# A change to a kernel

A Trainium2 kernel in raw Bass. Each change is traced through the code before it is run; then its result is given, and at the end why.

## The inputs

The reference program's inputs, by name, type and shape:

~~~text
L0_attn_x: float32 [8, 512, 256]
L0_attn_wq: float32 [64, 256]
L0_attn_wk: float32 [64, 256]
L0_attn_wv: float32 [64, 256]
L0_attn_wo: float32 [256, 64]
L0_ffn_gate_w: float32 [8, 256]
L0_ffn_wg: float32 [8, 256, 352]
L0_ffn_wu: float32 [8, 256, 352]
L0_ffn_wd: float32 [8, 352, 256]
L0_ffn_swg: float32 [256, 704]
L0_ffn_swu: float32 [256, 704]
L0_ffn_swd: float32 [704, 256]
L1_attn_Wq: float32 [256, 256]
L1_attn_bq: float32 [256]
L1_attn_Wk: float32 [256, 256]
L1_attn_bk: float32 [256]
L1_attn_Wv: float32 [256, 256]
L1_attn_bv: float32 [256]
L1_attn_Wp: float32 [256, 256]
L1_attn_bp: float32 [256]
L1_ffn_W1: float32 [8, 256, 1024]
L1_ffn_W2: float32 [8, 1024, 256]
L1_ffn_Wg: float32 [256, 8]
L1_ffn_bg: float32 [8]
~~~

## The kernel

This version passes the check below. Parts that the changes do not touch are left out, as marked.

~~~python
import itertools
from contextlib import ExitStack
import concourse.bass as bass
from concourse import mybir
F32 = mybir.dt.float32
F32R = mybir.dt.float32r
BF16 = mybir.dt.bfloat16
I32 = mybir.dt.int32
ALU = mybir.AluOpType
ACT = mybir.ActivationFunctionType
AX = mybir.AxisListType
P = 128
B, N, E = 8, 512, 256
TPB = N // P
NT = B * TPB
EC = E // P
D0 = 64
NX = 8
TOP = (2, 1)
INTER = 352
SI = 704
HID = 1024
NBLK = (NT * TOP[0] + NX - 1, NT * TOP[1] + NX - 1)
NBLK0, NBLK1 = NBLK
H, DH = 16, 16
G = 4
NG = H // G
ROWS_H = 3 * DH
ROWS_S, ROWS_T = 2 * ROWS_H, 2 * ROWS_H + 4
SLOTS = 4
EPS = 1e-5
MASKED = -3.0e38
DC = 3
IC = [P, P, INTER - 2 * P]
SC = [P] * 5 + [SI - 5 * P]
NC = len(SC)
HC = HID // P
CH = 4
BEGIN, LEAD, LAST_STAGE = (0, 1, 2, 4, 6, 8, 10, 12), 10, 10
BM = B - 2
MIX_STEPS = LEAD + NC * BM + 2
ROUTED_AT = BEGIN[-1] + LAST_STAGE + 1
NU = B * NG
PRE = 4 * NG
AGAIN_AT, VALUES_AT = 6, 10
FIRST_STEP = -PRE - 10
TURN_AT = (-11, 43)
EARLY_B = 5
EARLY = (EARLY_B * N - NX * (P - 1)) // P
GATE_AT = [PRE * b + (46 if b in (EARLY_B - 1, B - 1) else 50) for b in range(B)]
PICK_AT = [range(at + 2, at + 4) for at in GATE_AT]
RANKS_AT = [at + 4 for at in GATE_AT]
PLACES_AT = [range(at + 5, at + 7) if b == EARLY_B - 1 else range(at + 5, at + 8) for b, at in enumerate(GATE_AT)]
for b in (B - 2, B - 1):
    PICK_AT[b], RANKS_AT[b], PLACES_AT[b] = [GATE_AT[b] + 1], GATE_AT[b] + 2, [GATE_AT[b] + 3]
LIST_AT = [range(PLACES_AT[EARLY_B - 1][-1] + 1, PLACES_AT[EARLY_B - 1][-1] + 4), PLACES_AT[-1]]
LISTED_AT = [at[-1] for at in LIST_AT]
ROWS_AT = [130, 131, 134, 137, 140, 143, 146, 150, 154, 159, 161, 163]
UP_AT = ROWS_AT[1:] + [165]
DOWN_AT = [135, 138, 141, 144, 147, 152, 156, 160, 162, 164, 166, 168]
LATE_AT = LISTED_AT[1] + 9
ROWS_AT += [LATE_AT - 1] + [LATE_AT + 2 * k for k in range(NBLK1 - EARLY - 1)]
UP_AT += [LATE_AT + 2 * k for k in range(NBLK1 - EARLY)]
DOWN_AT += [LATE_AT + 2 * k + 3 for k in range(NBLK1 - EARLY)]
PIECES_AT = [[LISTED_AT[0] + 1 + n for n in range(EARLY_B * TPB // CH)],
             [LISTED_AT[1] + 1 + n // 2 for n in range(NT // CH)]]
FETCH_AT = [PIECES_AT[0][-1] + 2 + k for k in range(3)] + [at - 4 for at in ROWS_AT[3:EARLY]]
FETCH_AT += [max(at - 4, PIECES_AT[1][-1] + 2) for at in ROWS_AT[EARLY:]]
LAST_STEP = DOWN_AT[-1] + 3
LATER_AT, LATER_END = (-24, -22, -20, -18, -10, -6, -5, -4, -3, -2, -1, 0), 1
def due(step, k):
    return [b for b in range(B) if BEGIN[b] + k == step]
def chunk(step, k):
    n = step - LEAD - k
    return [divmod(n, NC)] if 0 <= n < NC * BM else []
def unit(step, first, n):
    u, i = divmod(step - first, 4)
    return [(u, i)] if 0 <= u < NU and i < n else []
def batch(step, first, n=1):
    b, i = divmod(step - first, PRE)
    return [(b, i)] if 0 <= b < B and i < n else []
def spread(step, at):
    return [(b, n) for n, first in enumerate(at) for b, _ in batch(step, first)]
def qk_due(step):
    return spread(step, (-9, -7, -1, 1))
def v_due(step):
    return spread(step, (-8, -2, 0, 4))
def residual_due(step):
    return spread(step, (29, 35))
def blocks_at(step, at, behind=0):
    return [k for k in range(NBLK1) if at[k] + behind == step]
def piece(step, behind=0):
    return [(i, n) for i in range(2) for n, at in enumerate(PIECES_AT[i]) if at + behind == step]
def later(step, behind=0):
    at = (LATER_AT + (LATER_END,))[behind:]
    return [(BM + n // NC, n % NC) for n in range(len(LATER_AT)) if at[n] == step]
def window(i):
    return max(i - 1, 0) * P, min(i + 2, TPB) * P
def norm_numbers():
    number = {}
    for step in range(MIX_STEPS):
        for k, norm in ((7, 1), (0, 0)):
            for b in due(step, k):
                number[norm, b] = len(number)
    for step in range(FIRST_STEP, LAST_STEP):
        for first, norm in ((36, 3), (-15, 2)):
            for b, _ in batch(step, first):
                number[norm, b] = len(number)
    return number
NORM = norm_numbers()
def build(nc, a, out):
    ctx = ExitStack()
    with ctx:
        def sb(name, shape, dt=F32):
            return ctx.enter_context(nc.sbuf_tensor(name, shape, dt))
        def sem(name):
            return ctx.enter_context(nc.semaphore(name))
        X = sb("X", [P, NT, E])
        ARENA = 32768
        arena_at = nc.sbuf_base
        arena = sb("arena", [P, ARENA])
        def over(name, word, shape, dt):
            return nc.alloc_sbuf_tensor_at(name, shape, dt, offset=arena_at + 4 * word)
# ... lines 124 to 130 left out
        before = sb("before", [P, P])
# ... lines 132 to 159 left out
        normed = [nc.dram_tensor(f"normed{l}", [NT * P, E], F32, kind="Internal").ap() for l in range(2)]
        resid = nc.dram_tensor("resid", [NT * P, E], F32, kind="Internal").ap()
        results = nc.dram_tensor("results", [NBLK0 * P, E], F32, kind="Internal").ap()
        strips = nc.dram_tensor("strips", [2, 2, H // 2, 3, DH, N], F32, kind="Internal").ap()
        psum = ctx.enter_context(nc.psum_tensor("psum", [P, 8, 512], F32))
        def carve(t, at, *shape):
            n = 1
            for s in shape:
                n *= s
            v = t[:, at:at + n]
            names = "abcd"[:len(shape)]
            if len(shape) > 1:
                v = v.rearrange(f"p ({' '.join(names)}) -> p {' '.join(names)}",
                                **{k: s for k, s in zip(names, shape)})
            return v
# ... lines 175 to 198 left out
        PAD = 2 * NT * P
# ... lines 200 to 237 left out
        heads = lambda v: v.rearrange("p (h d) -> p h d", d=DH)
        scale = (3.0 / D0) ** 0.5
        ident_made, iota_made, rows_made, consts_made = (
            sem(n) for n in ("ident_made", "iota_made", "rows_made", "consts_made"))
# ... lines 242 to 269 left out
        (pads_zeroed, key_pads_made, pads_made, moe_added, bias_added, v_made, hi_made, lo_made, maxima_placed,
         mx_made, maxima_made, p_exped, p_masked, less_made, shift_made, oT_made, rec_made, o_made, oT2_made, proj_added) = (
            sem(n) for n in (
                "pads_zeroed", "key_pads_made", "pads_made", "moe_added", "bias_added", "v_made", "hi_made", "lo_made",
                "maxima_placed", "mx_made", "maxima_made", "p_exped", "p_masked", "less_made", "shift_made", "oT_made", "rec_made",
                "o_made", "oT2_made", "proj_added"))
        aTs_read, pieces_read, count_made, masks_zeroed, token_step = (
            sem(n) for n in ("aTs_read", "pieces_read", "count_made", "masks_zeroed", "token_step"))
        block = ctx.enter_context(nc.Block())
        done, bank_of, in_bank = {}, {}, {}
        fills = [0] * 8
        def emptied(kind, *k):
# ... lines 282 to 295 left out
            if kind == "out":
                b, h = k
                return a_added, 2 * b + h + 1
            if kind == "up":
                b, c, u = k
                return (sil_made, aTs_made)[u], b * NC + c + 1
            if kind == "y":
                return s_added, k[0] + 1
            if kind == "counts":
                return route_step, SLOTS_AT
            if kind == "invert":
                return tokens_made, 1
            if kind == "ranks":
                return counted, k[0] + 1
            if kind == "list":
                return tokens_listed, k[0] + 1
            if kind == "rows":
                l, b = k
                return xsT_made[l], b + 1
            if kind == "up0":
                b, u = k
                return (sil0_made, hsil_made)[u], b + 1
            if kind == "h0":
                return aT0_made, k[0] + 1
            if kind == "down0":
                return y_made[0], k[0] + 1
            if kind == "scores":
                u, i, hd = k
                return mx_made, (u * TPB + i) * G + hd + 1
            if kind == "again":
                u, j, hd = k
                return p_exped, (u * TPB + j) * 2 + hd // 2 + 1
            if kind == "maxima":
                return maxima_placed, G // 2 * (k[0] + 1)
            if kind == "values":
                return oT_made, k[0] + 1
            if kind == "o":
                return o_made, k[0] + 1
            if kind == "qk":
                return lo_made, qk_number(*k) + 1
            if kind == "v":
                b, t = k
                return v_made, TPB * b + t + 1
            if kind == "project":
                b, c = k
                return oT2_made, 2 * b + c + 1
            if kind == "residual":
                b, half = k
                return proj_added, 2 * b + half + 1
            if kind == "up1":
                return h_made, k[0] + 1
            if kind == "down1":
                return y_made[1], k[0] + 1
            raise KeyError(kind)
        def fill(e, key, bk):
            if bk in in_bank:
                e.wait_ge(*emptied(*in_bank[bk]))
            fills[bk] += 1
            in_bank[bk], bank_of[key], done[key] = key, bk, (bank_full[bk], fills[bk])
        turns = {}
        def next_of(ring):
            n = turns.get(ring, 0)
            turns[ring] = n + 1
            return ring[n % len(ring)]
        def qk_number(b, c, i):
            return 4 * b + 2 * c + i
        PLACED, KEPT = 3, 3
        H_RING = ((2, 3), (4, 5))
        def a_ring(s):
            return (6, 7) if s >= LEAD else (6, 7, 0, 1, 2, 3, 4, 5)
        LIST_BANK, LIST_UNITS = (2, 3), range((LISTED_AT[0] + 2) // 4, (PIECES_AT[0][-1] + 1) // 4 + 1)
        AGAIN = (3, 4)
        Y_BANKS, LATER_Y, LATER_RING = (0, 1), (2, 5), ((0, 1), (3, 4))
        def m_ring(s):
            return (5, 6, 7) if s > LATER_END else (6, 7)
        def pT(u, j):
            return pT_slots[(u * TPB + j) % 5]
        def s_ring(u):
            return (0, 1) if u in (0, *LIST_UNITS) else (0, 1, 2)
        def xn_slot(norm, b):
            return NORM[norm, b] % 2
        def norm_number(norm, b):
            return NORM[norm, b] - 2 * B
        def wait_stored(e, norm, b):
            n = NORM[norm, b]
            before_it = [k for k, m in NORM.items() if m < n and m % 2 == n % 2 and k[0] in (1, 3)]
            if before_it and before_it[-1][0] == 3:
                e.wait_ge(tokens_kept[before_it[-1][1]], 16 * 2)
            elif before_it:
                e.wait_ge(normed_kept[n % 2], 16 * len(before_it))
        HOT_AT, SLOTS_AT, SLOT_AT, EXPERT_AT = 17, 33, 39, 42
        COUNTS_STEP, PIECES_STEP = 5, 13
        ROUTE_AT, INVERT_AT = 2048, 0
        V_NAMES = ("lg", "sc", "eq", "cand", "hot0", "hot1", "tot", "incl")
        route_tiles = {n: carve(work, ROUTE_AT + 256 * i, NT, NX) for i, n in enumerate(V_NAMES)}
        hot_r = [carve(work, INVERT_AT + i * CH * P // 2, CH * P // 2).bitcast(BF16)
                 .rearrange("p (t r) -> p t r", t=CH) for i in range(4)]
        HOT_B = CH * 3 * NBLK0 // 2
        hot_b = [carve(work, INVERT_AT + 4 * CH * P // 2 + i * HOT_B, HOT_B).bitcast(BF16)
                 .rearrange("p (t k b) -> p t k b", t=CH, k=3) for i in range(4)]
        def pe_turn_batch(e, norm, b, ring, halves=range(EC)):
            s = xn_slot(norm, b)
            e.wait_ge(xn_made, NORM[norm, b] + 1)
            for c in halves:
                bk = next_of(ring)
                fill(e, ("turn", norm, b, c), bk)
                for t in range(TPB):
                    m = e.transpose(psum[:, bk, t * P:(t + 1) * P], xn[:, s, t, c * P:(c + 1) * P], ident[:, :])
                m.then_inc(bank_full[bk], 1)
        def pe_gate(e, l, b, src, norm, ring):
            e.wait_ge(xnT_act, NORM[norm, b] + 1)
            e.wait_ge(xnT_dve, NORM[norm, b] + 1)
            bk = next_of(ring)
            fill(e, ("gate", l, b), bk)
            for t in range(TPB):
                for c in range(EC):
                    m = e.matmul(psum[:, bk, t * NX:(t + 1) * NX], src[:, c, t * P:(t + 1) * P], w_gate[:, l, c, :],
                                 start=(c == 0), stop=(c == EC - 1))
            m.then_inc(bank_full[bk], 1)
# ... lines 415 to 433 left out
        def pe_energy(e, b, ring):
            bk = next_of(ring)
            fill(e, ("energy", b), bk)
            e.wait_ge(kv_made, b + 1)
            for t in range(TPB):
                m = e.matmul(psum[0:D0, bk, 0:D0], kv_sb[:, b % 2, t, D0:2 * D0], kv_sb[:, b % 2, t, 0:D0],
                             start=(t == 0), stop=(t == TPB - 1))
            m.then_inc(bank_full[bk], 1)
        def pe_fold(e, b, ring):
            bk = next_of(ring)
            fill(e, ("fold", b), bk)
            e.wait_ge(en_made, b + 1)
            e.matmul(psum[0:D0, bk, 0:E], en_sb[0:D0, b % 2, :], w_o, start=True, stop=True).then_inc(bank_full[bk], 1)
        def pe_out0(e, b, ring):
            e.wait_ge(ew_made, b + 1)
            e.wait_ge(q_made, b + 1)
            for h in range(TPB // 2):
                bk = next_of(ring)
                fill(e, ("out", b, h), bk)
                for u in range(2):
                    t = 2 * h + u
                    m = e.matmul(psum[:, bk, u * E:(u + 1) * E], qT_sb[0:D0, b % 4, t * P:(t + 1) * P],
                                 ew_sb[0:D0, b % 2, :], start=True, stop=True)
                m.then_inc(bank_full[bk], 1)
# ... lines 458 to 481 left out
        def pe_shared_down(e, b, c, banks):
# ... lines 483 to 487 left out
            for t in range(TPB):
                m = e.matmul(psum[:, banks[t // 2], (t % 2) * E:(t % 2 + 1) * E], aT_s[0:w, q, t * P:(t + 1) * P], sdn[0:w, c, :],
                             start=(c == 0 and t % 2 == 0), stop=(c == NC - 1 and t % 2 == 1), skip_group_check=True)
                if c == NC - 1 and t % 2 == 1:
                    m.then_inc(bank_full[banks[t // 2]], 1)
                elif c < NC - 1 and t == TPB - 1:
                    m.then_inc(aTs_read, 1)
        def pe_counts(e, ring):
            bk = next_of(ring)
            fill(e, ("counts",), bk)
            e.wait_ge(route_step, HOT_AT)
            flat = route_tiles["eq"].rearrange("p t x -> p (t x)")
            e.matmul(psum[:, bk, 0:256], before[:, :], flat, start=True, stop=True)
            e.matmul(psum[:, bk, 256:512], ones[:, :], flat, start=True, stop=True).then_inc(bank_full[bk], 1)
        def pe_piece(e, n, ring):
# ... lines 503 to 508 left out
            for t in range(CH):
                m = e.matmul(psum[:, bk, 0:3 * NBLK0], hot_r[n % 4][:, t, :],
                             hot_b[n % 4][:, t, :, :].rearrange("p k b -> p (k b)"),
                             start=(n == 0 and t == 0), stop=(n == last and t == CH - 1))
            if n == last:
                m.then_inc(bank_full[bk], 1)
            else:
                m.then_inc(pieces_read, 1)
        def pe_mix(e):
# ... lines 518 to 546 left out
        def pe_turn_rows(e, l, b, xs, bk):
            fill(e, ("rows", l, b), bk)
            e.wait_ge(rows_got[b % 3], 16 * (b // 3 + 1 + (ROWS_BEFORE[b % 3] if l else 0)))
            for c in range(EC):
                m = e.transpose(psum[:, bk, c * P:(c + 1) * P], xs[:, b % 3, c * P:(c + 1) * P], ident[:, :])
            m.then_inc(bank_full[bk], 1)
        ROWS_BEFORE = [len(range(i, NBLK0, 3)) for i in range(3)]
# ... lines 554 to 635 left out
        def pe_maxima(e, u, ring):
            bk = next_of(ring)
            fill(e, ("maxima", u), bk)
            e.wait_ge(maxima_made, 2 * (u + 1))
            for t in range(TPB):
                m = e.transpose(psum[0:32 + G, bk, t * P:(t + 1) * P],
                                max_parts[:, t, :, :].rearrange("p a r -> p (a r)")[:, 0:32 + G].bitcast(F32), ident[:, :])
            m.then_inc(bank_full[bk], 1)
        def pe_values(e, u, ring):
            b, g = divmod(u, NG)
            bk = next_of(ring)
            fill(e, ("values", u), bk)
            for j in range(TPB):
                lo, hi = window(j)
                e.wait_ge(v_made, TPB * b + j + 1)
                e.wait_ge(p_masked, u * TPB + j + 1)
                for hh in range(G):
                    m = e.matmul(psum[32 * hh:32 * hh + 32, bk, lo:hi], v32[:, b % 2, j, G * g + hh, :],
                                 pT(u, j)[:, hh, 0:hi - lo], start=(j == 0), stop=(j == TPB - 1), skip_group_check=True)
            m.then_inc(bank_full[bk], 1)
        def pe_out_rows(e, u, ring):
            bk = next_of(ring)
            fill(e, ("o", u), bk)
            e.wait_ge(oT_made, u + 1)
            for t in range(TPB):
                m = e.transpose(psum[:, bk, t * P:(t + 1) * P], oT[:, t * P:(t + 1) * P], ident[:, :])
            m.then_inc(bank_full[bk], 1)
# ... lines 663 to 676 left out
        def pe_v(e, b, t, ring):
            xs = NORM[2, b] % 2
            bk = next_of(ring)
            fill(e, ("v", b, t), bk)
            for k in range(EC):
                m = e.matmul(psum[:, bk, 0:E], xnT[:, xs, k, t * P:(t + 1) * P], w_qkv[:, k, 2 * E:3 * E],
                             start=(k == 0), stop=(k == EC - 1))
            m.then_inc(bank_full[bk], 1)
        def pe_project(e, b, c, ring):
            bk = next_of(ring)
            fill(e, ("project", b, c), bk)
            e.wait_ge(o_made, NG * (b + 1))
            for t in range(TPB):
                m = e.transpose(psum[:, bk, t * P:(t + 1) * P], o[:, t, c * P:(c + 1) * P], ident[:, :])
            m.then_inc(bank_full[bk], 1)
        def pe_residual(e, b, half, t, ring):
            if t == 0:
                fill(e, ("residual", b, half), next_of(ring))
                e.wait_ge(oT2_made, 2 * (b + 1))
            bk = bank_of["residual", b, half]
            at = (2 * half + t) * P
            for c in range(EC):
                m = e.matmul(psum[:, bk, t * E:(t + 1) * E], oT2[:, c, at:at + P], w_p[:, c, :],
                             start=(c == 0), stop=(c == EC - 1))
            if t == 1:
                m.then_inc(bank_full[bk], 1)
        def pe_ranks(e, b, ring):
            bk = next_of(ring)
            fill(e, ("ranks", b), bk)
            n = TPB * NX
            e.wait_ge(picked, b + 1)
            e.matmul(psum[:, bk, 0:n], before[:, :], chosen[:, :, 1:], start=True, stop=False, skip_group_check=True)
            m = e.matmul(psum[:, bk, 0:n], ones[:, :], sums[:, :, 0:TPB], start=False, stop=True, skip_group_check=True)
            if b in (EARLY_B - 1, B - 1):
                m = e.matmul(psum[:, bk, n:n + NX], ones[:, :], sums[:, :, TPB], start=False, stop=True,
                             skip_group_check=True)
            m.then_inc(bank_full[bk], 1)
# ... lines 714 to 727 left out
        def pe_up1(e, k):
            e.wait_ge(xsT_made[1], k + 1)
            e.wait_ge(w1_got[k % 2], 16 * (k // 2 + 1))
            for u in range(2):
                fill(e, ("up1", k, u), u)
                for q in range(N // P):
                    at = u * N + q * P
                    for c in range(EC):
                        m = e.matmul(psum[:, u, q * P:(q + 1) * P], w1_now[k % 2][:, c, at:at + P],
                                     xsT1[:, k % 2, c * P:(c + 1) * P], start=(c == 0), stop=(c == EC - 1))
                m.then_inc(bank_full[u], 1)
        def pe_down1(e, k, ring):
            bk = next_of(ring)
            fill(e, ("down1", k), bk)
            e.wait_ge(h_made, k + 1)
            e.wait_ge(w2_got[k % 2], 16 * (k // 2 + 1))
            for c in range(HC):
                m = e.matmul(psum[:, bk, 0:E], hT1[:, k % 2, c * P:(c + 1) * P], w2_now[k % 2][:, c, :],
                             start=(c == 0), stop=(c == HC - 1))
            m.then_inc(bank_full[bk], 1)
        def pe_attention(e):
            for s in range(FIRST_STEP, LAST_STEP):
                ring = m_ring(s)
                for half in range(2):
# ... lines 752 to 762 left out
                    if half == 0:
                        for u, _ in unit(s, 4, 1):
                            pe_maxima(e, u, ring)
                    else:
                        for u, _ in unit(s, VALUES_AT, 1):
                            pe_values(e, u, ring)
                        for u, _ in unit(s, VALUES_AT + 3, 1):
                            pe_out_rows(e, u, ring)
                        for b, t in v_due(s):
# ... lines 772 to 793 left out
        def _(e):
            pe_mix(e)
            pe_experts0(e)
            pe_attention(e)
        def keep_normed(e, l, b):
            norm = (1, 3)[l]
            s = xn_slot(norm, b)
            e.wait_ge(xn_made, NORM[norm, b] + 1)
            e.dma_start(normed[l].rearrange("(b t p) c -> p b t c", p=P, t=TPB)[:, b, :, :],
                        xn[:, s, :, :]).then_inc(tokens_kept[b] if l else normed_kept[s], 16)
        def keep_residual(e, b):
            e.wait_ge(proj_added, 2 * (b + 1))
            e.dma_start(resid.rearrange("(b t p) c -> p b t c", p=P, t=TPB)[:, b, :, :],
                        X[:, b * TPB:(b + 1) * TPB, :]).then_inc(tokens_kept[b], 16)
        def act_turned(e, norm, b, dst):
            e.wait_ge(*done["turn", norm, b, 0])
            e.activation(dst, psum[:, bank_of["turn", norm, b, 0], :], ACT.Copy).then_inc(xnT_act, 1)
        def xnT_free(e, norm, b):
            before_it = [k for k, n in NORM.items() if n == NORM[norm, b] - 2]
            if norm == 0 and b >= 2:
                e.wait_ge(*done["q0", b - 2])
            if norm in (2, 3) and before_it[0][0] == 2:
                e.wait_ge(*done["v", before_it[0][1], TPB - 1])
                e.wait_ge(*done["qk", before_it[0][1], EC - 1, 1])
            if norm in (2, 3) and before_it[0][0] == 3:
                e.wait_ge(*done["gate", 1, before_it[0][1]])
        def act_mix(e):
# ... lines 821 to 828 left out
            for s in range(MIX_STEPS):
                for b in due(s, 9):
                    act_turned(e, 1, b, xnT_all[:, b, 0, :])
                for b in due(s, 5):
# ... lines 833 to 835 left out
                    e.activation(ew_sb[0:D0, b % 2, :], psum[0:D0, bank_of["fold", b], 0:E], ACT.Copy,
                                 scale=scale).then_inc(ew_made, 1)
                for b in due(s, 4):
                    if b >= 2:
# ... lines 840 to 853 left out
                if s == ROUTED_AT:
                    e.wait_ge(route_step, 2)
                    e.activation(route_tiles["sc"], route_tiles["lg"], ACT.Exp).then_inc(exp_made, 1)
        def act_silu(e, b, c):
            n = b * NC + c
            if n >= 2:
                e.wait_ge(aTs_made, n - 1)
            e.wait_ge(*done["up", b, c, 0])
            at = SC[c] if c == NC - 1 else 0
            e.activation(sil[0:SC[c], n % 2, :], psum[at:at + SC[c], bank_of["up", b, c, 0], :],
                         ACT.Silu).then_inc(sil_made, 1)
        def act_turned_rows(e, l, b, xsT):
            if b >= 2:
                e.wait_ge(*done["up0" if l == 0 else "up1", b - 2, 1])
            e.wait_ge(*done["rows", l, b])
            e.activation(xsT[:, b % 2, :], psum[:, bank_of["rows", l, b], 0:E], ACT.Copy).then_inc(xsT_made[l], 1)
# ... lines 870 to 882 left out
        def act_attention(e):
# ... lines 884 to 886 left out
            for s in range(FIRST_STEP, LAST_STEP):
                for k in blocks_at(s, ROWS_AT, 1):
                    act_turned_rows(e, 1, k, xsT1)
                for k in blocks_at(s, UP_AT, 1):
                    act_hidden1(e, k)
                for u, j in unit(s, AGAIN_AT, 4):
                    act_exp(e, u, j, 0)
                for norm, first in ((2, TURN_AT[0]), (3, TURN_AT[1])):
                    for b, _ in batch(s, first):
                        xnT_free(e, norm, b)
                        act_turned(e, norm, b, xnT[:, NORM[norm, b] % 2, 0, :])
                for u, _ in unit(s, VALUES_AT + 1, 1):
                    if u > 0:
                        e.wait_ge(*done["o", u - 1])
                    e.wait_ge(*done["values", u])
                    e.activation(oT, psum[:, bank_of["values", u], :], ACT.Copy).then_inc(oT_made, 1)
                for u, j in unit(s, AGAIN_AT, 4):
                    act_exp(e, u, j, 1)
                for b, t in qk_due(s):
# ... lines 906 to 908 left out
                for b, _ in batch(s, 28):
                    act_projected(e, b, 0)
                    act_projected(e, b, 1)
                for first, norm in ((-14, 2), (37, 3)):
                    for b, i in batch(s, first, 2):
                        act_norm(e, norm, b, (2 * i, 2 * i + 1))
                        if norm == 3 and b >= B - 2 and i == 1:
                            keep_residual(e, b)
                            keep_normed(e, 1, b)
                for b, c in later(s):
                    act_silu(e, b, c)
        def act_norm(e, norm, b, tiles):
            n, s = NORM[norm, b], xn_slot(norm, b)
            if tiles[0] == 0:
                e.wait_ge(shift_made, norm_number(norm, b) + 1)
                last = [k for k, m in NORM.items() if m == n - 2][0]
                e.wait_ge(*done["turn", *last, EC - 1])
                wait_stored(e, norm, b)
            for t in tiles:
                i = b * TPB + t
                m = e.activation(xn[:, s, t, :], X[:, i, :], ACT.Identity, bias=shift[:, i:i + 1], scale=rstd[:, i:i + 1])
            if tiles[-1] == TPB - 1:
                m.then_inc(xn_made, 1)
        def act_exp(e, u, j, half):
            w = window(j)[1] - window(j)[0]
            if half == 0 and u == 0 and j == 0:
                e.wait_ge(moe_added, 2 * TPB)
            n = u * TPB + j
            if half == 0 and n >= 5:
                e.wait_ge(*done["values", (n - 5) // TPB])
            bk = bank_of["again", u, j, 2 * half]
            for i in range(2):
                e.wait_ge(*done["again", u, j, 2 * half + i])
            if w > 2 * P:
                src = psum[:, bk:bk + 2, 0:w]
            else:
                src = psum[:, bk, :].rearrange("p (h n) -> p h n", h=2)
            e.activation(pT(u, j)[:, 2 * half:2 * half + 2, 0:w], src, ACT.Exp, scale=1.0 / E ** 0.5).then_inc(p_exped, 1)
        def act_place_maxima(e, u):
            if u >= SLOTS:
                e.wait_ge(*done["again", u - SLOTS, TPB - 1, G - 1])
            e.wait_ge(*done["maxima", u])
            for half in range(G // 2):
                e.activation(qT[ROWS_S:ROWS_T, u % SLOTS, half, :], psum[32 * half:32 * half + G, bank_of["maxima", u], :],
                             ACT.Copy).then_inc(maxima_placed, 1)
        def act_projected(e, b, c):
            if c == 0 and b > 0:
                e.wait_ge(*done["residual", b - 1, 1])
            e.wait_ge(*done["project", b, c])
            e.activation(oT2[:, c, :], psum[:, bank_of["project", b, c], :], ACT.Copy).then_inc(oT2_made, 1)
        def act_high(e, b, c, i):
            if EC * b + c > 0:
                e.wait_ge(strips_kept[i], 16 * KEPT * (EC * b + c))
            if qk_number(b, c, i) == 0:
                e.wait_ge(bias_loaded, 16 * 4)
            e.wait_ge(*done["qk", b, c, i])
            e.activation(hi[:, i, :], psum[:, bank_of["qk", b, c, i], :], ACT.Identity,
                         bias=b_qk[:, i, c:c + 1]).then_inc(hi_made, 1)
        def act_hidden1(e, k):
            if k >= 2:
                e.wait_ge(*done["down1", k - 2])
            e.wait_ge(*done["up1", k, 1])
            e.activation(hT1[:, k % 2, :], psum[:, 0:2, :].rearrange("p a n -> p (a n)"),
                         ACT.Gelu_apprx_tanh).then_inc(h_made, 1)
        @block.scalar
        def _(e):
            act_mix(e)
            act_experts0(e)
            act_attention(e)
        n_stats = [0]
        def dve_stats(e, t):
            n = n_stats[0]
            n_stats[0] += 1
            e.bn_stats(stats[:, t % (2 * TPB), :], X[:, t, :]).then_inc(stats_made, 1)
        def dve_scale(e, norm, b):
            ts = range(b * TPB, (b + 1) * TPB)
            n = NORM[norm, b]
            e.wait_ge(stats_made, n_stats[0])
            for t in ts:
                m = e.bn_aggr(mv[:, t, :], stats[:, t % (2 * TPB), :])
            m.then_inc(mv_made, 1)
            e.wait_ge(mv_made, n + 1)
            s = slice(b * TPB, (b + 1) * TPB)
            if norm >= 2:
                e.tensor_scalar(less[:, s], mv[:, s, 0], -1.0, None, ALU.mult).then_inc(less_made, 1)
            e.tensor_scalar(veps[:, s], mv[:, s, 1], EPS, None, ALU.add).then_inc(veps_made, 1)
# ... lines 995 to 1007 left out
        def dve_turned(e, norm, b, dst):
            e.wait_ge(*done["turn", norm, b, 1])
            e.tensor_copy(dst, psum[:, bank_of["turn", norm, b, 1], :]).then_inc(xnT_dve, 1)
        def dve_gate(e, b):
            e.wait_ge(*done["gate", 0, b])
            e.tensor_copy(logits[:, b * TPB:(b + 1) * TPB, :],
                          psum[:, bank_of["gate", 0, b], 0:TPB * NX].rearrange("p (t x) -> p t x", x=NX)
                          ).then_inc(logits_made, 1)
        def dve_consts(e):
            e.wait_ge(iota_made, 1)
            e.tensor_copy(count[:, :], iota_i[:, :]).then_inc(count_made, 1)
            e.wait_ge(rows_made, 1)
            e.tensor_copy(row_no[:, :], token_of[:, 0, 0:1])
            e.memset(restart[:, :, :], 1.0).then_inc(count_made, 1)
            e.wait_ge(count_made, 2)
            e.memset(restart[:, :, 0:1], 0.0)
            e.tensor_scalar(blk_first[:, :], blk_no[:, 0:NT], float(P), None, ALU.mult)
            e.tensor_scalar(descending[:, :], blk_no[:, 0:NX], -1.0, float(NX), ALU.mult, ALU.add).then_inc(consts_made, 1)
        def dve_mix(e):
            dve_consts(e)
            finder = dve_find(e)
            for s in range(MIX_STEPS):
# ... lines 1030 to 1067 left out
                if s >= ROUTED_AT:
                    for _ in range(4 if s < ROUTED_AT + 12 else 2):
                        next(finder, None)
            for _ in finder:
                pass
        def dve_hidden(e, b, c):
            n, w = b * NC + c, SC[c]
            if n >= 3:
                b3, c3 = divmod(n - 3, NC)
                if c3 == NC - 1:
                    e.wait_ge(*done["y", b3, 1])
                else:
                    e.wait_ge(aTs_read, b3 * (NC - 1) + c3 + 1)
            e.wait_ge(sil_made, n + 1)
            e.wait_ge(*done["up", b, c, 1])
            e.tensor_tensor(aT_s[0:w, n % 3, :], sil[0:w, n % 2, :], psum[0:w, bank_of["up", b, c, 1], :],
                            ALU.mult).then_inc(aTs_made, 1)
        def dve_shared_add(e, b, banks):
            t0 = b * TPB
            for i in range(2):
                e.wait_ge(*done["y", b, i])
            rows = X[:, t0:t0 + TPB, :].rearrange("p (a t) c -> p a (t c)", a=2)
            for i in range(2):
                m = e.tensor_tensor(rows[:, i, :], rows[:, i, :], psum[:, banks[i], :], ALU.add)
            m.then_inc(s_added, 1)
        n_route = [0]
        def dve_route(e):
            top, nblk, at = TOP[0], NBLK0, ROUTE_AT
            v = route_tiles
            sm = lambda i: small[:, i, :]
            wide = lambda s: s.rearrange("p (t o) -> p t o", o=1).broadcast_to([P, NT, NX])
            each = lambda s: s.rearrange("p (o x) -> p o x", o=1).broadcast_to([P, NT, NX])
            def then(instruction):
                n_route[0] += 1
                instruction.then_inc(route_step, 1)
                e.wait_ge(route_step, n_route[0])
# ... lines 1104 to 1106 left out
            yield
            then(e.tensor_tensor(v["lg"], logits[:, :, :], wide(sm(0)), ALU.subtract))
            yield
            e.wait_ge(exp_made, 1)
# ... lines 1111 to 1113 left out
            yield
            then(e.tensor_tensor(v["sc"], v["sc"], wide(sm(2)), ALU.mult))
            yield
            for j in range(top):
                hot = v[f"hot{j}"]
                then(e.tensor_reduce(sm(3 + j), v["sc"], AX.X, ALU.max))
                yield
                then(e.tensor_tensor(v["eq"], v["sc"], wide(sm(3 + j)), ALU.is_equal))
                yield
                then(e.tensor_tensor(v["cand"], v["eq"], each(descending[:, :]), ALU.mult))
# ... lines 1124 to 1200 left out
        def dve_invert(e):
            part = small[:, 0:4, :]
            for i in range(2):
                e.wait_ge(normed_kept[i], 16 * sum(n % 2 == i for (m, _), n in NORM.items() if m == 1))
            for j in range(TOP[0]):
                ints = [part[:, i, :].bitcast(I32) for i in range(2)]
# ... lines 1207 to 1240 left out
        def dve_find(e):
            yield from dve_route(e)
            yield from dve_invert(e)
        n_picks = [0]
        def dve_link(e, instruction):
            n_picks[0] += 1
            n = n_picks[0]
            instruction.then_inc(pick_step, 1)
            yield
            e.wait_ge(pick_step, n)
        def dve_no_tokens(e):
            e.memset(jump[:, NX - 1:NX], float(PAD))
            e.memset(max_parts[:, :, :, :].bitcast(F32), 0.0)
            e.memset(chosen[:, :, 0:1], 0.0)
            e.memset(restart1, 1.0).then_inc(so_far_made, 1)
            e.wait_ge(so_far_made, 1)
            e.memset(restart1.rearrange("p (x t) -> p x t", x=NX)[:, :, 0:1], 0.0).then_inc(so_far_made, 1)
# ... lines 1258 to 1318 left out
        def dve_list_piece(e, i, n):
# ... lines 1320 to 1328 left out
            if m >= 2:
                e.wait_ge(ones_read, m - 1 if i == 0 else max(m - 2, len(PIECES_AT[0]) - 1))
            e.tensor_tensor(one_r[m % 2], repeat(count[:, :]), spread(places[:, 0, ts], P), ALU.is_equal)
            e.tensor_tensor(one, repeat(block_row[:, 0:w]), spread(places[:, 1, ts], w), ALU.is_equal).then_inc(one_hot_made, 1)
# ... lines 1333 to 1350 left out
        def dve_result(e, k):
            if k >= 3:
                e.wait_ge(out_kept[k % 3], 16 * (k // 3))
            e.wait_ge(xrow_got[k % 4], 16 * (k // 4 + 1))
            e.wait_ge(*done["down1", k])
            e.tensor_tensor(y1[:, k % 3, :], psum[:, bank_of["down1", k], 0:E], xr1[:, k % 4, :],
                            ALU.add).then_inc(y_made[1], 1)
# ... lines 1358 to 1441 left out
        def got_slot(t, j):
            if t < TPB:
                return first_got[:, 2 * t + j, :], gathered[2 * t + j], 16
            k = 2 * (t - TPB) + j
            return c_got[:, k % 4, :], gathered[k % 4], 16 * (k // 4 + 2)
        def dve_add_fetched(e, t, j):
            src, got, n = got_slot(t, j)
            if j == 0:
                e.wait_ge(s_added, t // TPB + 1)
            else:
                e.wait_ge(moe_added, 2 * t + 1)
            e.wait_ge(got, n)
            e.scalar_tensor_tensor(X[:, t, :], src, top_w[:, j, t:t + 1], X[:, t, :], ALU.mult,
                                   ALU.add).then_inc(moe_added, 1)
        def dve_v(e, b, t):
            if t == 0:
                e.wait_ge(pads_made, 1)
                if b >= 2:
                    e.wait_ge(*done["values", NG * (b - 2) + NG - 1])
                if b == 0:
                    e.wait_ge(bias_loaded, 16 * 4)
            e.wait_ge(*done["v", b, t])
            e.tensor_tensor(v32[:, b % 2, t, :, 0:DH], heads(psum[:, bank_of["v", b, t], 0:E]), heads(b_v[:, :]),
                            ALU.add).then_inc(v_made, 1)
        def dve_low(e, b, c, i):
            e.wait_ge(hi_made, qk_number(b, c, i) + 1)
            e.scalar_tensor_tensor(lo[:, i, :], psum[:, bank_of["qk", b, c, i], :], b_qk[:, i, c:c + 1],
                                   hi[:, i, :].bitcast(F32), ALU.add, ALU.subtract).then_inc(lo_made, 1)
        def dve_mask(e, u, i, hd):
            b, g = divmod(u, NG)
            lo_key, hi_key = window(i)
            w, off, n = hi_key - lo_key, i * P - lo_key, (u * TPB + i) * G + hd
            at = w * (hd % 2) if w <= 2 * P else 0
            if n >= 2:
                e.wait_ge(mx_made, n - 1)
            e.wait_ge(*done["scores", u, i, hd])
            e.tensor_tensor_reduce(
                masked[:, n % 2, 0:w], psum[:, bank_of["scores", u, i, hd], at:at + w], mask[:, P - off:P - off + w], 1.0,
                MASKED, ALU.add, ALU.max, mx[:, b % 2, i, G * g + hd:G * g + hd + 1]).then_inc(mx_made, 1)
        def dve_maxima(e, u):
            b, g = divmod(u, NG)
            m_in = mx[:, b % 2, :, G * g:G * g + G].rearrange("p t (a h) -> p t a h", a=G // 2)
            high, low = (max_parts[:, :, :, 0:G].rearrange("p t a (h s) -> p t a h s", s=2)[:, :, :, :, s] for s in range(2))
            if u > 0:
                e.wait_ge(*done["maxima", u - 1])
            e.wait_ge(mx_made, (u + 1) * TPB * G)
            e.tensor_scalar(high, m_in, -1.0, None, ALU.mult).then_inc(maxima_made, 1)
            e.wait_ge(maxima_made, 2 * u + 1)
            e.scalar_tensor_tensor(low, m_in, -1.0, high.bitcast(F32), ALU.mult, ALU.subtract).then_inc(maxima_made, 1)
        def dve_out_rows(e, u):
            b, g = divmod(u, NG)
            v = psum[:, bank_of["o", u], :].rearrange("p (t h f) -> p t h f", t=TPB, h=G)
            if g == 0 and b > 0:
                e.wait_ge(*done["project", b - 1, 1])
            if u > 0:
# ... lines 1497 to 1503 left out
        def dve_residual(e, b, half):
            t0 = b * TPB + 2 * half
            e.wait_ge(bias_added, b + 1)
            e.wait_ge(*done["residual", b, half])
            e.tensor_tensor(X[:, t0:t0 + 2, :].rearrange("p t c -> p (t c)"), X[:, t0:t0 + 2, :].rearrange("p t c -> p (t c)"),
                            psum[:, bank_of["residual", b, half], :], ALU.add).then_inc(proj_added, 1)
        @block.vector
        def _(e):
            dve_mix(e)
            dve_experts0(e)
            dve_attention(e)
# ... lines 1515 to 1532 left out
        def pool_scale(e, norm, b):
            s = slice(b * TPB, (b + 1) * TPB)
            e.wait_ge(veps_made, NORM[norm, b] + 1)
            e.tensor_tensor(rstd[:, s], veps[:, s], minus_half[:, s], ALU.pow).then_inc(rstd_made, 1)
            if norm >= 2:
                e.wait_ge(less_made, norm_number(norm, b) + 1)
                e.wait_ge(rstd_made, NORM[norm, b] + 1)
                e.tensor_tensor(shift[:, s], less[:, s], rstd[:, s], ALU.mult).then_inc(shift_made, 1)
        def pool_rows(e, l, b, xs, n=NT * P):
            if b >= 3:
                e.wait_ge(*done["rows", l, b - 3])
            e.indirect_dma_start(out=xs[:, b % 3, :], out_offset=None, in_=normed[l][0:n, :],
                                 in_offset=bass.IndirectOffsetOnAxis(ap=token_of[:, l, b:b + 1], axis=0)
                                 ).then_inc(rows_got[b % 3], 16)
        def pool_experts0(e):
            e.wait_ge(tokens_made, 1)
            for s in (B - 2, B - 1):
                e.wait_ge(*done["energy", s])
            for i in range(2):
                e.wait_ge(normed_kept[i], 16 * sum(n % 2 == i for (m, _), n in NORM.items() if m == 1))
            for b in range(NBLK0):
                pool_rows(e, 0, b, xs0)
                if b % 4 == 0 and 0 < b < 4 * SLOTS:
                    e.wait_ge(rows_got[b % 3], 16 * (b // 3 + 1))
                    pool_key_pads(e, b // 4 - 1)
        def pool_fetch(e, t, j):
            dst, got, _ = got_slot(t, j)
            if t == 0 and j == 0:
                for i in range(3):
                    e.wait_ge(result_kept[i], 16 * len(range(i, NBLK0, 3)))
                e.wait_ge(*done["down0", NBLK0 - 1])
            n = 2 * t + j
            if t >= TPB:
                e.wait_ge(moe_added, n - 3)
            e.indirect_dma_start(out=dst, out_offset=None, in_=results,
                                 in_offset=bass.IndirectOffsetOnAxis(ap=slot_of[:, j, t:t + 1], axis=0)
                                 ).then_inc(got, 16)
        def pool_key_pads(e, i):
            if i == 0:
                for k in range(2):
                    e.wait_ge(*done["y", BM - 1, k])
                e.wait_ge(*done["gate", 0, B - 1])
            ones_at = kz[i][ROWS_S:ROWS_T, :, :]
            e.memset(kz[i][0:ROWS_S, :, :].bitcast(F32), 0.0)
            e.memset(ones_at.bitcast(F32), 1.0).then_inc(pads_zeroed, 1)
            e.wait_ge(pads_zeroed, i + 1)
            e.affine_select(out=ones_at[:, 0::2, :], in_=ones_at[:, 0::2, :].bitcast(F32), compare_op=ALU.is_ge, fill=0.0, base=1,
                            pattern=[[0, G // 2], [0, N]], channel_multiplier=-1)
            e.affine_select(out=ones_at[:, 1::2, :], in_=ones_at[:, 1::2, :].bitcast(F32), compare_op=ALU.is_ge, fill=0.0, base=-2,
                            pattern=[[0, G // 2], [0, N]], channel_multiplier=1).then_inc(key_pads_made, 1)
            e.wait_ge(key_pads_made, i + 1)
        def pool_value_pads(e):
            e.wait_ge(moe_added, 2 * TPB)
            e.memset(v32[:, :, :, :, DH + 1:], 0.0)
            e.memset(v32[:, :, :, :, DH:DH + 1], 1.0).then_inc(pads_made, 1)
        def pool_attention(e):
            for s in range(FIRST_STEP, LAST_STEP):
                for b, _ in batch(s, -12):
                    t0 = b * TPB
                    e.wait_ge(xn_made, NORM[2, b] + 1)
                    if b == 0:
                        e.wait_ge(bias_loaded, 16 * 4)
                    e.tensor_tensor(X[:, t0:t0 + TPB, :], X[:, t0:t0 + TPB, :],
                                    b_p[:, :].rearrange("p (o c) -> p o c", o=1).broadcast_to([P, TPB, E]),
                                    ALU.add).then_inc(bias_added, 1)
                for u, j in unit(s, AGAIN_AT, 4):
                    w = window(j)[1] - window(j)[0]
                    e.wait_ge(p_exped, (u * TPB + j + 1) * 2)
                    if j > 0:
                        m = e.affine_select(out=pT(u, j)[:, :, 0:P], in_=pT(u, j)[:, :, 0:P], compare_op=ALU.is_ge, fill=0.0,
                                            base=0, pattern=[[0, G], [1, P]], channel_multiplier=-1)
                    if j < TPB - 1:
                        m = e.affine_select(out=pT(u, j)[:, :, w - P:w], in_=pT(u, j)[:, :, w - P:w], compare_op=ALU.is_ge,
                                            fill=0.0, base=0, pattern=[[0, G], [-1, P]], channel_multiplier=1)
                    m.then_inc(p_masked, 1)
                for b, i in batch(s, -PRE - 10, 2 * TPB):
                    pool_fetch(e, b * TPB + i // 2, i % 2)
                if s == -13:
                    pool_value_pads(e)
                    e.wait_ge(pads_made, 1)
                    pool_key_pads(e, SLOTS - 1)
                for first, norm in ((-15, 2), (36, 3)):
                    for b, _ in batch(s, first):
                        pool_scale(e, norm, b)
                for k in blocks_at(s, FETCH_AT):
                    pool_rows1(e, k)
                for k in blocks_at(s, UP_AT):
                    pool_residual1(e, k)
                for k in blocks_at(s, DOWN_AT, 2):
                    pool_out(e, k)
        def pool_rows1(e, k):
            if k in (0, EARLY):
                e.wait_ge(tokens_listed, 1 if k == 0 else 2)
                for b in range(EARLY_B) if k == 0 else range(EARLY_B, B):
                    e.wait_ge(tokens_kept[b], 16 * 2)
            pool_rows(e, 1, k, xs1, early_rows(k))
        def early_rows(k):
            return (EARLY_B if k < EARLY else B) * N
        def pool_residual1(e, k):
            if k == 0:
                e.wait_ge(moe_added, 2 * NT)
            if k >= 4:
                e.wait_ge(y_made[1], k - 3)
            e.indirect_dma_start(out=xr1[:, k % 4, :], out_offset=None, in_=resid[0:early_rows(k), :],
                                 in_offset=bass.IndirectOffsetOnAxis(ap=token_of[:, 1, k:k + 1], axis=0)
                                 ).then_inc(xrow_got[k % 4], 16)
        def pool_out(e, k):
            e.wait_ge(y_made[1], k + 1)
            e.indirect_dma_start(out=out_rows, out_offset=bass.IndirectOffsetOnAxis(ap=token_out[:, k:k + 1], axis=0),
                                 in_=y1[:, k % 3, :], in_offset=None, bounds_check=NT * P - 1,
                                 oob_is_err=False).then_inc(out_kept[k % 3], 16)
        @block.gpsimd
        def _(e):
            pool_consts(e)
            for (norm, b), n in NORM.items():
                if norm < 2:
                    pool_scale(e, norm, b)
            pool_experts0(e)
            pool_attention(e)
        def sp_keep(e, b, c, i):
            m = EC * b + c
            if m >= 2:
                for u in (2 * m - 4, 2 * m - 3):
                    e.wait_ge(qk_placed[u % SLOTS], 16 * PLACED * (u // SLOTS + 1))
            e.wait_ge(hi_made, qk_number(b, c, i) + 1)
            e.wait_ge(lo_made, qk_number(b, c, i) + 1)
            for part, src in enumerate(((hi, hi, lo), (hi, lo, hi))[i]):
                e.dma_start(strips[m % 2, i, :, part, :, :], src[:, i, :].bitcast(F32)).then_inc(strips_kept[i], 16)
        def sp_place(e, u):
            slot, m, h0 = u % SLOTS, u // 2, G * (u % 2)
            if u < SLOTS:
                e.wait_ge(key_pads_made, max(u + 1, SLOTS - 1))
            if u >= SLOTS:
                e.wait_ge(*done["again", u - SLOTS, TPB - 1, G - 1])
            for i in range(2):
                e.wait_ge(strips_kept[i], 16 * KEPT * (m + 1))
# ... lines 1669 to 1675 left out
        def sp_first_weights(e, k):
            if k in (0, EARLY):
                e.wait_ge(experts_listed, 1 if k == 0 else 2)
            if k == 0:
                e.wait_ge(*done["again", NU - 3, TPB - 1, G - 1])
            if k == 1:
                e.wait_ge(*done["values", NU - 2])
            if k >= 2:
                e.wait_ge(*done["up1", k - 2, 1])
            x = e.value_load(blk_expert[0:1, 1, k:k + 1], min_val=0, max_val=NX - 1)
            e.dma_start(w1_now[k % 2].rearrange("p c n -> p (c n)"),
                        a["w1"][bass.ds(x, 1), :, :].rearrange("x p n -> p (x n)")).then_inc(w1_got[k % 2], 16)
        def sp_second_weights(e, k):
            if k < 2:
                e.wait_ge(*done["again", (NU - 4, NU - 2)[k], TPB - 1, G - 1])
            else:
                e.wait_ge(*done["down1", k - 2])
            x = e.value_load(blk_expert[0:1, 1, k:k + 1], min_val=0, max_val=NX - 1)
            e.dma_start(w2_now[k % 2].rearrange("p c n -> p (c n)"),
                        a["w2"][bass.ds(x, 1), :, :].rearrange("x p n -> p (x n)")).then_inc(w2_got[k % 2], 16)
# ... lines 1696 to 1742 left out
def kernel(**inputs):
# ... lines 1744 to 1763 left out
    aps = {k[3:]: nc.dram_tensor(k, v.shape, mybir.dt.from_np(v.dtype), kind="ExternalInput").ap()
           for k, v in arrays.items()}
    out = nc.dram_tensor("out", arrays["in_x"].shape, F32, kind="ExternalOutput").ap()
# ... lines 1767 to 1769 left out
~~~

## The check

Each version is built for the chip and then run in the instruction-level simulator with its race detector on. The run must end, and the outputs must be finite and agree with the reference within bounds. A version can fail by a data race, a semaphore race, a deadlock, NaN or inf, wrong values, a read of memory that it has not written, or a refusal by the build. The simulator fills memory that was never written with NaN and refuses most reads of bytes that still belong to an earlier tile.

## Change 1, to the kernel above

~~~diff
--- before.py
+++ after.py
@@ -42,7 +42,7 @@
 ROUTED_AT = BEGIN[-1] + LAST_STAGE + 1
 NU = B * NG
 PRE = 4 * NG
-AGAIN_AT, VALUES_AT = 6, 10
+AGAIN_AT, VALUES_AT = 7, 11
 FIRST_STEP = -PRE - 10
 TURN_AT = (-11, 43)
 EARLY_B = 5
@@ -323,8 +323,7 @@
                 u, i, hd = k
                 return mx_made, (u * TPB + i) * G + hd + 1
             if kind == "again":
-                u, j, hd = k
-                return p_exped, (u * TPB + j) * 2 + hd // 2 + 1
+                return p_exped, exps_before(*k) + 1
             if kind == "maxima":
                 return maxima_placed, G // 2 * (k[0] + 1)
             if kind == "values":
@@ -366,6 +365,10 @@
         LIST_BANK, LIST_UNITS = (2, 3), range((LISTED_AT[0] + 2) // 4, (PIECES_AT[0][-1] + 1) // 4 + 1)
         AGAIN = (3, 4)
         Y_BANKS, LATER_Y, LATER_RING = (0, 1), (2, 5), ((0, 1), (3, 4))
+        def exps_before(u, j, hd):
+            wide = [window(n)[1] - window(n)[0] > 2 * P for n in range(TPB)]
+            per = [G if w else G // 2 for w in wide]
+            return u * sum(per) + sum(per[:j]) + (hd if j < TPB and wide[j] else hd // 2)
         def m_ring(s):
             return (5, 6, 7) if s > LATER_END else (6, 7)
         def pT(u, j):
@@ -936,14 +939,15 @@
             n = u * TPB + j
             if half == 0 and n >= 5:
                 e.wait_ge(*done["values", (n - 5) // TPB])
-            bk = bank_of["again", u, j, 2 * half]
             for i in range(2):
-                e.wait_ge(*done["again", u, j, 2 * half + i])
-            if w > 2 * P:
-                src = psum[:, bk:bk + 2, 0:w]
-            else:
-                src = psum[:, bk, :].rearrange("p (h n) -> p h n", h=2)
-            e.activation(pT(u, j)[:, 2 * half:2 * half + 2, 0:w], src, ACT.Exp, scale=1.0 / E ** 0.5).then_inc(p_exped, 1)
+                hd = 2 * half + i
+                bk = bank_of["again", u, j, hd]
+                e.wait_ge(*done["again", u, j, hd])
+                if w > 2 * P:
+                    e.activation(pT(u, j)[:, hd, 0:w], psum[:, bk, 0:w], ACT.Exp, scale=1.0 / E ** 0.5).then_inc(p_exped, 1)
+                elif i == 1:
+                    e.activation(pT(u, j)[:, hd - 1:hd + 1, 0:w], psum[:, bk, :].rearrange("p (h n) -> p h n", h=2), ACT.Exp,
+                                 scale=1.0 / E ** 0.5).then_inc(p_exped, 1)
         def act_place_maxima(e, u):
             if u >= SLOTS:
                 e.wait_ge(*done["again", u - SLOTS, TPB - 1, G - 1])
@@ -1597,7 +1601,7 @@
                                     ALU.add).then_inc(bias_added, 1)
                 for u, j in unit(s, AGAIN_AT, 4):
                     w = window(j)[1] - window(j)[0]
-                    e.wait_ge(p_exped, (u * TPB + j + 1) * 2)
+                    e.wait_ge(p_exped, exps_before(u, j, G - 1) + 1)
                     if j > 0:
                         m = e.affine_select(out=pT(u, j)[:, :, 0:P], in_=pT(u, j)[:, :, 0:P], compare_op=ALU.is_ge, fill=0.0,
                                             base=0, pattern=[[0, G], [1, P]], channel_multiplier=-1)
~~~

### Trace

1. Hunks in order.
   - `AGAIN_AT, VALUES_AT` go from 6, 10 to 7, 11. This moves the second score pass, exp, masking, values, the oT copy and out-rows.
   - `emptied("again")` now returns `exps_before(*k) + 1` on `p_exped`.
   - `exps_before` is a new helper.
   - `act_exp` takes one ACTIVATE per head for a wide window and one per pair for a narrow window. It touches `pT_slots`, banks 3 and 4, and `p_exped`.
   - The Pool mask waits for `exps_before(u, j, G - 1) + 1`.

2. Counts. `window` gives (0,256), (0,384), (128,512), (256,512), so the widths are 256, 384, 384, 256. Then `wide` is [F,T,T,F] and `per` is [2,4,4,2], with sum 12. ACT increments are:
   - (0,0): 1, 2.
   - (0,1): 3 to 6.
   - (0,2): 7 to 10.
   - (0,3): 11, 12.

   The helper gives (0,0,1) → 0+1 = 1, (0,1,0) → 2+0+1 = 3, (0,1,3) → 6, (0,2,0) → 7 and (0,3,3) → 10+1+1 = 12. For a middle unit, (15,2,1) → 180+6+1+1 = 188, the second head of that tile. Last, (31,3,3) → 372+10+1+1 = 384. The counter equals the increments issued by `act_exp`.

3. Does the Pool wait cover all four heads? For (0,1) it waits 6, for (0,3) it waits 12, and for (31,3) 384. `p_exped` rises only through ACT in the printed lines, and ScalarE's queue is strict FIFO by the Trainium skill's TensorE page. Reaching the last value therefore implies the earlier ones, and `affine_select` over `pT(u, j)[:, :, ...]` sees finished heads.

4. Are bank refills safe? In a wide tile, head 0 would sit in bank 3, head 1 in 4 and head 2 again in 3, under `AGAIN = (3, 4)`. Refilling bank 3 waits for count 3 in unit 0, which is the exp that read head 0; bank 4 waits for 4. A narrow bank holds heads 0 and 1. Its value is 1 for either key, and that single exp reads the whole bank after both `done` waits. No read is left unprotected by the finer count.

5. Operands. Wide: `pT(u, j)[:, hd, 0:w]` is [P, 384] against `psum[:, bk, 0:384]` in fp32, one bank, 1536 bytes. Narrow: `hd - 1:hd + 1` at hd = 1 gives heads 0:2, and at hd = 3 gives 2:4, each [P,2,256] against the 512-word bank viewed as (h=2, n=256). The order of heads is that of the old slice `2 * half:2 * half + 2`. ScalarE may read PSUM; the output is SBUF.

6. Is `bank_of["again", u, j, hd]` defined for odd hd in a narrow tile? The old code read it only for even hd, though it read `done` for both. Lines 554 to 635, with `pe_again`, are left out. `dve_mask` reads `bank_of["scores", u, i, hd]` for odd narrow heads, so the sibling pass records the bank per head. `fill` records both dictionaries together. The `pe_again` entry itself cannot be confirmed, and a missing key would stop the build.

7. pT reuse. There are five slots, n = 4u+j. The wait stays under `half == 0 and n >= 5`, before either head is written. For n = 5 it is values 0: PE values at step 11, exp(1,1) at 4+7+1 = 12. For n = 65 (u=16, j=1) values 15 is at 71 and the exp at 72. For n = 127 the wait is values 30 at 131, exp at 134. Each producer is in an earlier step. Values 0 waits `p_masked` 4, given by Pool in step 10, before step 11.

8. oT and v32. The ACT copy of unit u is at 4u+12 and waits for out-rows u-1 at PE step 4u+10. `dve_v(b,0)` waits values of unit 4(b-2)+3, now at 16b-9, while the PE v product is at 16b-8. Both waits point backwards.

9. qT slots. `act_place_maxima` and `sp_place` wait for again(u-4, 3), now at PE step 4u-6, whereas maxima(u) is at 4u+4. These stay backward.

10. Does the end overlap the expert phase? again(31,3) moves to 134, values 31 to 135, out-rows 31 to 138. `w1_now[0]` waits again(29,3) at 127 and is used at `UP_AT[0]` = 131. `w1_now[1]` waits values 30 at 131 and is used at 134. `w2_now` waits again(28,3) and again(30,3), at 123 and 130. `DOWN_AT[0]` is 135. These weight loads take explicit waits on the moved events, so the shift carries them. Second-list pieces run at 162 to 165, after the last again. Overlays of the remaining expert buffers are in unprinted lines.

11. Is the projection still behind out-rows? For the last unit of a batch, PE out-rows is at 16b+26, formerly +25. ACT projects at +28, so the PE transposes cannot be later than that step. `pe_project` waits `o_made`, NG*(b+1). If `dve_out_rows` follows at +27, one step of slack is lost. A cycle would require DVE to be blocked before it by PE work issued after the projection. The call sites on both engines are left out, so no such cycle is shown.

12. Can the m ring close a loop? Ring (5,6,7) is in use once s > 1. Values(u) at 4u+11 is emptied by the oT copy at 4u+12, which ACT issues after exp half 0. `pe_maxima` at 4u+12 is in PE half 0. If it reuses the values bank, it needs that copy, which needs again half 0 of the same step. Lines 752 to 762 precede maxima; an again call there makes the chain run forward. ACT issues the copy before exp half 1, so half 1 of PE is not needed. The placement itself is not printed.

13. Is the residual bank held too long? It is filled at t = 0 and released after t = 1. A refill between them needs three ring turns. The moved values and out-rows calls change which turns fall around steps 29 and 35, but the spacing of the two t calls is left out. This is an open liveness risk rather than a found cycle.

14. Weighing. Counts, bank reads, pT reuse and first-step order (maxima at 4, again at 7) agree. No data or semaphore race follows from the printed lines. The riskiest new access is the per-head read of `psum[:, bk, 0:w]` with the bank refilled underneath; `return p_exped, exps_before(*k) + 1` closes it with exact values. What remains is a deadlock from changed ring order or lost slack, and less likely a missing bank key. The forecast is a pass, with deadlock as the main alternative.

Verdict before the run: it passes the check (chance of passing: 69 in 100).

### Result

The version passed the check. It also gave the right result on a Trainium2 chip.

## Why change 1 passed

A near version deadlocked:

~~~text
DeadlockException: Deadlock detected!
simulate(): machine quiescent with 13 timeline(s) still parked — deadlock:
  Core 0: PE waits for ACT, ACT waits for PE.
  Core 0: PE is stuck at I-7286 (Matmult, kernel.py:632): p_exped (Sem221) is 10 and must be >= 11. ACT I-13032 (Activation, kernel.py:946) would add 1, but comes 1 instruction after I-13031, where ACT is stuck; 245 more instructions would add to it.
  Core 0: ACT is stuck at I-13031 (EventSemaphore, just before kernel.py:946): bank_full7 (Sem166) is 74 and must be >= 75. PE I-7313 (Matmult, kernel.py:653) would add 1, but comes 21 instructions after I-7286, where PE is stuck; 87 more instructions would add to it.
[cut]
~~~

From that version to this one (the hunks that bear on the fault; 4 others are left out):

~~~diff
--- before.py
+++ after.py
@@ -43,5 +43,5 @@
 NU = B * NG
 PRE = 4 * NG
-AGAIN_AT, VALUES_AT = 6, 11
+AGAIN_AT, VALUES_AT = 7, 11
 FIRST_STEP = -PRE - 10
 TURN_AT = (-11, 43)
~~~

The place most easily broken is reuse of the five `pT` slots. `act_exp` runs `e.wait_ge(*done["values", (n - 5) // TPB])` before its first ACTIVATE of a tile. For u = 1, j = 1, n = 5, so it waits for values 0.

In the near version, with `AGAIN_AT, VALUES_AT = 6, 11`, that exp and values 0 both fall in step 11. PE must finish issuing the second-pass matmuls of this tile before values 0. The third head needs a bank that the first half's exp must empty: the old formula gives (4 + 1) * 2 + 1 = 11. The message shows this ring: PE waits for `p_exped` >= 11 at 10, and ACT waits for `bank_full7` >= 75. PE I-7313, likely the end of values 0, comes 21 instructions after the stuck I-7286.

Here `AGAIN_AT, VALUES_AT = 7, 11` puts the exp in step 12 and leaves values 0 in step 11. The original 6, 10 kept the same distance of four. The finer `exps_before` count alone would not break the ring, since even the first head's exp stands behind the values wait; that mix was not run. The rule comes from code and message: on in-order queues, PE must issue values u-1 before the third head of the second pass of tile 1 of unit u.

The trace in hindsight. The forecast was right. Step 7 decided it: values 0 at 11 against exp (1,1) at 12, with 71 against 72 and 131 against 134 also correct. Step 10 has two false numbers: "again(29,3) at 127" is 4 * 29 + 7 + 3 = 126, and "at 123" for again(28,3) is 122; its 130 is right. Neither alters the finding.

Steps 6, 11, 12 and 13 rested partly on left-out call sites. The pass settles the bank key of step 6, since the build ran, and shows no deadlock from steps 11 to 13. Step 14 named deadlock as the main alternative but placed it in ring order or lost slack, not in the `pT` wait that catches the near version.

To carry over. When two stages of a step-scheduled pipeline are shifted, recompute for the first reused slot whether its consumer is issued in an earlier step than the producer that waits for it. A same-step pair needs its order within the step checked against the bank refills.
